# A change to a kernel

A Trainium2 kernel in raw Bass. Each change is traced through the code before it is run; then its result is given, and at the end why.

## The inputs

From the reference program:

~~~python
kernel_name = 'mk_seq_preln_d1_jaxref_r4_d07f15'
_drawn_inputs = setup_inputs
def setup_inputs(seed: int=0):
    np.random.seed(seed)
    _w = jnp.asarray
    def _L0_attn_setup():
        import jax, jax.numpy as jnp
        import numpy as np
        D_MODEL = 256
        NUM_HEADS = 16
        D_HEAD = 64
        N_CTX = 512
        BATCH = 2
        SEQ = 512
        NEG = 10000000000.0
        key = jax.random.key(seed)
        kx, kk, kq, kv, ko = jax.random.split(key, 5)
        s = 1.0 / np.sqrt(D_MODEL)
        x = jax.random.normal(kx, (BATCH, SEQ, D_MODEL), dtype=jnp.float32)
        W_K = jax.random.normal(kk, (NUM_HEADS, D_HEAD, D_MODEL), dtype=jnp.float32) * s
        W_Q = jax.random.normal(kq, (NUM_HEADS, D_HEAD, D_MODEL), dtype=jnp.float32) * s
        W_V = jax.random.normal(kv, (NUM_HEADS, D_HEAD, D_MODEL), dtype=jnp.float32) * s
        W_O = jax.random.normal(ko, (D_MODEL, D_HEAD * NUM_HEADS), dtype=jnp.float32) * s
        return {'x': x, 'W_K': W_K, 'W_Q': W_Q, 'W_V': W_V, 'W_O': W_O}
    _L0_attn_in = _L0_attn_setup()
    def _L0_ffn_setup():
        import jax, jax.numpy as jnp
        import numpy as np
        NUM_EXPERTS = 8
        TOP_K = 2
        D_MODEL = 256
        EXPERT_CAP = 128
        B, S = (4, 512)
        key = jax.random.key(seed)
        ks = jax.random.split(key, 4)
        scale = 1.0 / np.sqrt(D_MODEL)
        x = jax.random.normal(ks[0], (B, S, D_MODEL), dtype=jnp.float32)
        gate_w = jax.random.normal(ks[1], (D_MODEL, NUM_EXPERTS), dtype=jnp.float32) * scale
        w1 = jax.random.normal(ks[2], (NUM_EXPERTS, D_MODEL, EXPERT_CAP), dtype=jnp.float32) * scale
        b1 = jnp.zeros((NUM_EXPERTS, EXPERT_CAP), dtype=jnp.float32)
        w2 = jax.random.normal(ks[3], (NUM_EXPERTS, EXPERT_CAP, D_MODEL), dtype=jnp.float32) * (1.0 / np.sqrt(EXPERT_CAP))
        b2 = jnp.zeros((NUM_EXPERTS, D_MODEL), dtype=jnp.float32)
        return {'x': x, 'gate_w': gate_w, 'w1': w1, 'b1': b1, 'w2': w2, 'b2': b2}
    _L0_ffn_in = _L0_ffn_setup()
    _d = {'L0_attn_x': _L0_attn_in['x'], 'L0_attn_W_K': _L0_attn_in['W_K'], 'L0_attn_W_Q': _L0_attn_in['W_Q'], 'L0_attn_W_V': _L0_attn_in['W_V'], 'L0_attn_W_O': _L0_attn_in['W_O'], 'L0_ffn_gate_w': _L0_ffn_in['gate_w'], 'L0_ffn_w1': _L0_ffn_in['w1'], 'L0_ffn_b1': _L0_ffn_in['b1'], 'L0_ffn_w2': _L0_ffn_in['w2'], 'L0_ffn_b2': _L0_ffn_in['b2']}
    _x0 = _d['L0_attn_x']
    _d['L0_attn_x'] = jax.random.normal(jax.random.fold_in(jax.random.key(seed), 1), (8, 512, 256), dtype=_x0.dtype)
    del _x0
    return _d
def setup_inputs(seed=0):
    import zlib
    import numpy as np
    out = dict(_drawn_inputs(seed))
    spreads = {'L0_ffn_b1': (0.0, 0.1), 'L0_ffn_b2': (0.0, 0.1)}
    factors = {}
    for name, (base, spread) in spreads.items():
        noise = np.random.default_rng([zlib.crc32(name.encode()), seed]).standard_normal(out[name].shape)
        drawn = base * np.exp(spread * noise) if base else spread * noise
        out[name] = jnp.asarray(drawn.astype(out[name].dtype))
    for name, factor in factors.items():
        out[name] = (out[name] * factor).astype(out[name].dtype)
    return out
~~~

## The kernel

This version passes the check below. Parts that the changes do not touch are left out, as marked.

~~~python
from contextlib import ExitStack
import itertools
import concourse.bass as bass
from concourse import mybir
ALU = mybir.AluOpType
ACT = mybir.ActivationFunctionType
AX = mybir.AxisListType
F32 = mybir.dt.float32
F32R = mybir.dt.float32r
I32 = mybir.dt.int32
U32 = mybir.dt.uint32
P = 128
# ... lines 13 to 18 left out
def need(eng, sem, count):
    if count > 0:
        eng.wait_ge(sem, count)
def build_layer(nc, x, wq_t, wk_t, wv_t, wo_t, gate_w, w1, b1_t, w2, b2, out):
    NB, SEQ, D = x.shape
    F = wq_t.shape[1]
    NE, _, CAP = w1.shape
    DH = 64
    NH = F // DH
    NPAIR = NH // 2
    NT = SEQ // P
    NC = D // P
# ... lines 31 to 33 left out
    SW = P * NT * (NT + 1) // 2
    WSZ = NC * F
    NS = NSPARSE
# ... lines 37 to 40 left out
    PT_AT = {0: 0, 1: 512, 3: 896, 2: 1024}
# ... lines 42 to 85 left out
    GB = 2 * P
    REGION = NS * SEQ + GB
# ... lines 88 to 97 stand in the diff
        def bank(name):
            return ctx.enter_context(nc.psum_tensor(name, [P, BANK], F32))
        def sem(name):
            return ctx.enter_context(nc.semaphore(name))
# ... lines 102 to 108 stand in the diff
        s_sb = sb("s_sb", [P, 2, SW])
        pt_sb = sb("pt_sb", [P, 2, 2, SW])
# ... lines 111 to 113 left out
        earlier = sb("earlier", [P, P], F32R)
        ones = sb("ones", [P, 1], F32R)
        bn_parts = sb("bn_parts", [P, NT, 6])
        bn_mv = sb("bn_mv", [P, NT, 2])
# ... lines 118 to 120 left out
        euler = sb("euler", [P, 1])
# ... lines 122 to 129 stand in the diff
        mv_moe = sb("mv_moe", [P, NT, 2])
# ... lines 131 to 134 left out
        before = sb("before", [P, NE, NE])
# ... lines 136 to 141 left out
        tok_w = sb("tok_w", [P, NB, NT])
        counts = sb("counts", [P, 33])
# ... lines 144 to 150 stand in the diff
            return w_part(i, part)[:, a * SEQ:(a + 1) * SEQ]
# ... lines 152 to 158 left out
        w1_both = w_split[:, 4 * WSZ:6 * WSZ].rearrange("p (r n) -> p r n", r=2)
        w2_both = w_split[:, 2 * WSZ:4 * WSZ].rearrange("p (r n) -> p r n", r=2)
# ... lines 161 to 166 stand in the diff
        b2_raw = spare[:, 768:768 + D]
        h_sb = [s_sb[:, r, 0:SEQ] for r in range(2)]
        h_sel = [pt_sb[:, 1, r, 0:SEQ] for r in range(2)]
        xmT = zT[:, :, 0:NC, :]
# ... lines 171 to 182 stand in the diff
                return spare
# ... lines 184 to 193 left out
        up_bank = [kq_bank, pt_bank[0]]
# ... lines 195 to 197 left out
        xgT_bank = sc_bank[0:2]
        hg_bank = [kq_bank[:, 0:GB], sc_bank[2][:, 0:GB]]
# ... lines 200 to 204 left out
        d_small = sem("d_small")
        d_w1, d_w2, d_b2, d_b2lo = sem("d_w1"), sem("d_w2"), sem("d_b2"), sem("d_b2lo")
        d_dup = sem("d_dup")
        d_out = sem("d_out")
# ... lines 209 to 215 left out
        sc_ready, sc_masked = sem("sc_ready"), sem("sc_masked")
        exp_done, inv_done, p_ready = sem("exp_done"), sem("inv_done"), sem("p_ready")
        pt_ready, pt_copied = sem("pt_ready"), sem("pt_copied")
# ... lines 219 to 223 left out
        d_scatter = sem("d_scatter")
        helper_step = sem("helper_step")
        tab_step = sem("tab_step")
        d_pad = sem("d_pad")
        gates_hi, gates_lo, pick_ready = sem("gates_hi"), sem("gates_lo"), sem("pick_ready")
        moe_w_hi, zero_set = sem("moe_w_hi"), sem("zero_set")
        w1_lo, w2_lo, b2_lo = sem("moe_w1_lo"), sem("moe_w2_lo"), sem("moe_b2_lo")
# ... lines 231 to 256 stand in the diff
            if unit[0:2] == ("mxt", NB - 1):
# ... lines 258 to 263 left out
        def x_tiles(b, t, n):
            return x_sb[:, (b * NT + t) * D:(b * NT + t + n) * D]
        block = ctx.enter_context(nc.Block())
        @block.sync
        def _(sp):
# ... lines 269 to 275 left out
            def duplicate(pair):
                sp.wait_ge(kq_lo, 2 * pair + 1)
                need(sp, d_dup, 32 * pair)
                for head, (src, dst) in enumerate(((0, 64), (64, 0))):
                    sp.dma_start(k_dup[dst:dst + 64, pair % 2, head, :, :].bitcast(F32),
                                 k_dup[src:src + 64, pair % 2, head, :, :].bitcast(F32)).then_inc(d_dup, 16)
            duplicate(0)
            sp.wait_ge(w_lo, 2)
            for c in range(2):
# ... lines 285 to 296 stand in the diff
            for a in range(NT):
                sp.dma_start(w1_raw[:, a, :].rearrange("p (e c h) -> p e c h", e=2, c=NC),
                             w1[2 * a:2 * a + 2].rearrange("e (c p) h -> p e c h", p=P)).then_inc(d_w1, 16)
# ... lines 300 to 311 stand in the diff
                sp.dma_start(w2_raw[:, a, :].rearrange("p (e d) -> p e d", e=2),
                             w2[2 * a:2 * a + 2].rearrange("e p d -> p e d")).then_inc(d_w2, 16)
# ... lines 314 to 357 stand in the diff
            pool.memset(minus_half[:, :], -0.5).then_inc(const_set, 1)
# ... lines 359 to 364 left out
            pool.affine_select(out=ident[:, :], in_=ident[:, :], compare_op=ALU.not_equal, fill=1.0,
                               base=0, pattern=[[-1, P]], channel_multiplier=1).then_inc(const_set, 1)
            pool.affine_select(out=mask[:, SEQ - P:SEQ], in_=mask[:, SEQ - P:SEQ], compare_op=ALU.is_ge,
# ... lines 368 to 373 stand in the diff
                pool.wait_ge(pool_step, b + 1)
                pool.tensor_tensor(rstd[:, :], var_eps[:, :], minus_half[:, :], ALU.pow).then_inc(rstd_ready, 1)
            def rsqrt_moe(b):
                pool.wait_ge(ln_moe_step, 2 * b + 2)
                pool.tensor_scalar(var_moe[:, :], mv_moe[:, :, 1], EPS, None, ALU.add).then_inc(moe_pool_step, 1)
# ... lines 379 to 381 left out
            def shift(b):
# ... lines 383 to 397 left out
            def scatter(r, sent):
# ... lines 399 to 405 stand in the diff
                    pool.wait_ge(moe_w_hi, a // 2 + 1)
                    pool.tensor_tensor(w_quarter(2, 1, a), w1_raw[:, a, :],
                                       w_quarter(2, 0, a).bitcast(F32), ALU.subtract).then_inc(w1_lo, 1)
            def w2_low(parts):
                for a in parts:
                    pool.wait_ge(moe_w_hi, a // 2 + 3)
                    pool.tensor_tensor(w_quarter(1, 1, a), w2_raw[:, a, :],
                                       w_quarter(1, 0, a).bitcast(F32), ALU.subtract).then_inc(w2_lo, 1)
# ... lines 414 to 416 left out
            for b in range(NB):
                for h in range(NH):
# ... lines 419 to 422 left out
                    if h == 6 and b == 0:
                        pool.iota(counts[:, 0:32].bitcast(I32), [[1, 32]], base=0, channel_multiplier=0)\
                            .then_inc(const_set, 1)
                        pool.iota(counts[:, 32:33].bitcast(I32), [[0, 1]], base=0, channel_multiplier=1)\
                            .then_inc(const_set, 1)
                    if h in SENT_IN and 0 <= b - 2 < NS:
                        scatter(b - 2, SENT_IN[h])
                    if h == 9 and b > 0:
                        rsqrt_moe(b - 1)
# ... lines 432 to 434 left out
                        w2_low(W2_LO_IN[h])
# ... lines 436 to 482 stand in the diff
                act.wait_ge(landed, count)
                act.activation(dst, src, ACT.Copy).then_inc(done, 1)
            def attention_weight_hi(i, count=16):
                weight_hi(w_raw[i], w_part(i, 0).rearrange("p (c f) -> p c f", c=2), d_w[i], count, w_hi)
            def xnt_hi(unit, bank=aux_bank):
                act.wait_ge(aux_ready, aux_at[unit] + 1)
                act.activation(unit_parts(unit)[:, 0, unit[2], :], bank[:, :], ACT.Copy).then_inc(xn_hi, 1)
            def take_unit(unit, bank=aux_bank):
                kind, b, n = unit
# ... lines 492 to 527 left out
            def z_part(pair):
                act.wait_ge(z_ready, pair + 1)
                need(act, aux_ready, z_used(pair % NPAIR, pair // NPAIR))
                act.activation(zT[:, 0, pair % HALF, :], z_bank[:, :], ACT.Copy).then_inc(z_hi, 1)
            def gate_exp(r):
                act.wait_ge(route_step, routed(r, HEAD))
# ... lines 534 to 540 stand in the diff
# ... lines 541 to 560 left out
            for b in range(NB):
                for h in range(NH):
# ... lines 563 to 591 left out
                    if head == 0:
                        for t in range(NT):
# ... lines 594 to 608 stand in the diff
                act.activation(hg_parts[j % 2][0], hg[j % 2], ACT.Copy).then_inc(hg_hi, 1)
            def use_gelu():
                act.activation(var_eps[:, 0:1], b1_sb[:, 0:1], ACT.Gelu)
            last_head, last_pair = NH * NB - 1, NPAIR * NB - 1
# ... lines 613 to 622 stand in the diff
                act.wait_ge(selT_made, m + 1)
                for t in range(NT):
                    act.activation(selT[m][32 * t:32 * t + 32, t * P:(t + 1) * P],
                                   selT_bank[32 * t:32 * t + 32, 0:P], ACT.Copy).then_inc(selT_ready, 1)
            def normalise_moe(t):
# ... lines 628 to 640 stand in the diff
                    selT_copy(0)
                if j in NORM_IN:
# ... lines 643 to 647 left out
            for m in range(ND):
                for e in range(NE):
# ... lines 650 to 656 stand in the diff
                    act.activation(h_hi[e % 2], h_sel[e % 2], ACT.Copy).then_inc(h_hi_ready, 1)
# ... lines 658 to 660 left out
        def _(dve):
# ... lines 662 to 689 left out
            def normalise(b):
# ... lines 691 to 697 stand in the diff
# ... lines 698 to 700 left out
# ... lines 701 to 707 stand in the diff
                parts, u = unit_parts(unit), unit[2]
                dve.wait_ge(xn_hi, split_at[unit] + 1)
                dve.tensor_tensor(parts[:, 1, u, :], bank[:, :], parts[:, 0, u, :].bitcast(F32),
                                  ALU.subtract).then_inc(aux_free, 1)
# ... lines 712 to 759 left out
                def link(ins):
                    step[0] += 1
                    ins.then_inc(route_step, 1)
                    dve.wait_ge(route_step, step[0])
# ... lines 764 to 795 left out
            def select(r, part=None):
# ... lines 797 to 812 left out
                else:
                    need(dve, selT_made, r - NS)
                    link(dve.tensor_scalar(sel_pad[:, :, 0:2 * NE].rearrange("p t (r e) -> p t r e", r=2),
                                           rank.unsqueeze(2).broadcast_to([P, NT, 2, NE]), 1.5, None, ALU.is_lt))
            def token_weights(r):
                link = linker(r, WEIGHTS)
                chosen = sel[:, :, :].bitcast(F32) if r < NS else sel_pad[:, :, 0:NE]
                link(dve.tensor_tensor(gate[:, :, :], gate[:, :, :], chosen, ALU.mult))
                link(dve.tensor_reduce(tok_w[:, r, :], gate[:, :, :], AX.X, ALU.add))
            def take_places(r):
                n = aux_at["places", r, 0]
                dve.wait_ge(aux_ready, n + 1)
                dve.tensor_tensor(logit[:, :, :], place_part[:, 0:NT, :], base[:, :].unsqueeze(1).broadcast_to(tile_bc),
                                  ALU.add).then_inc(route_step, 1)
                dve.wait_ge(route_step, routed(r, SELECT) + 1)
                dve.tensor_tensor(base[:, :], base[:, :], place_part[:, NT, :], ALU.add).then_inc(aux_free, 1)
            def slots(r):
                link = linker(r, SLOTS, 1)
                at = logit[:, :, :]
                dve.wait_ge(aux_free, aux_at["places", r, 0] + 1)
                link(dve.tensor_tensor(at, at, sel[:, :, :].bitcast(F32), ALU.mult))
# ... lines 834 to 840 stand in the diff
                dve.tensor_scalar(earlier[:, :], mask[:, SEQ - P:SEQ], 0.0, None, ALU.is_lt).then_inc(helper_step, 1)
                dve.tensor_scalar(ones[:, :], mask[:, 0:1], 0.0, None, ALU.is_equal).then_inc(helper_step, 1)
                dve.wait_ge(helper_step, 3)
# ... lines 844 to 850 stand in the diff
                    dve.wait_ge(tab_step, done[0])
                def room(at, *shape):
                    size = 1
                    for n in shape:
                        size *= n
                    space = spare[:, at:at + size]
                    return space if len(shape) == 1 else space.rearrange("p (a b) -> p a b", b=shape[1])
                expert, block_no, channel = counts[:, 0:NE], counts[:, 0:NBLK], counts[:, 32:33]
                most = NS * SEQ // GB
                number, limit, blocks, first, end = (room(32 * i, n) for i, n in
# ... lines 861 to 870 stand in the diff
                    link(dve.tensor_scalar(limit, counts[:, 0:most], float(GB), None, ALU.mult))
                    link(dve.tensor_tensor(over, number.unsqueeze(2).broadcast_to([P, NE, most]),
# ... lines 873 to 888 left out
                if part == 3:
                    link(dve.tensor_scalar(owner, owner, float(NE - 1), None, ALU.min))
                    link(dve.tensor_copy(tab_exp, owner))
                    link(dve.tensor_copy(tab_end, base[:, :]))
                    link(dve.tensor_scalar(hot[:, 0:1], channel, float(NE), None, ALU.subtract))
# ... lines 894 to 911 stand in the diff
# ... lines 912 to 922 left out
            for b in range(NB):
                for h in range(NH):
# ... lines 925 to 967 left out
                    if b == 0 and h == 8:
                        weight_lo(gate_raw[:, :, :], gates_w[:, :, 0, :], gates_w[:, :, 1, :], gates_hi, 1, gates_lo)
                    if b == NB - 1 and h in TABLES_IN:
# ... lines 971 to 992 stand in the diff
# ... lines 993 to 1007 left out
                if j == LOGITS_BESIDE + 2:
# ... lines 1009 to 1015 stand in the diff
                for t in range(NT):
# ... lines 1017 to 1033 stand in the diff
                    last = dve.scalar_tensor_tensor(
                        x_tiles(NS + m, t, 1), y_bank[t // 2][:, (t % 2) * D:(t % 2) * D + D],
                        tok_w[:, NS + m, t:t + 1], x_tiles(NS + m, t, 1), ALU.mult, ALU.add)
                    if t % 2 == 1:
                        last.then_inc(res_ready, 1)
            for m in range(ND):
                for e in range(NE):
# ... lines 1041 to 1060 left out
                        select(NS + 1)
# ... lines 1062 to 1068 stand in the diff
                terms = [(s[i], v[j]) for s, v in pairs for i, j in ((0, 0), (0, 1), (1, 0))]
                for n, (s, v) in enumerate(terms):
                    last = pe.matmul(out_ap, s, v, start=(n == 0), stop=(n == len(terms) - 1))
                return last
# ... lines 1073 to 1181 left out
            for b in range(NB):
                for h in range(NH):
# ... lines 1184 to 1226 left out
                        k_or_q(pair + 1, wq, 1)
# ... lines 1228 to 1248 stand in the diff
                need(pe, yg_ready, j - 1)
                for s in range(2):
                    y = yg_bank[j % 2][:, s * D:(s + 1) * D]
                    pe.matmul(y, block_hot[:, j:j + 1].broadcast_to([P, P]), b2s[0], start=True, stop=False)
                    parts = [hg_parts[j % 2][r][:, s * P:(s + 1) * P] for r in range(2)]
# ... lines 1254 to 1314 left out
            def down(n):
                m, e = n // NE, n % NE
                pe.wait_ge(h_lo_ready, n + 1)
                for t in range(NT):
# ... lines 1319 to 1324 left out
                    for i, j in ((0, 0), (0, 1), (1, 0)):
                        last = pe.matmul(y, h[i], w2s[j][:, e, :], start=False,
# ... lines 1327 to 1332 stand in the diff
# ... lines 1333 to 1368 left out
~~~

## The check

Each version is built for the chip and then run in the instruction-level simulator with its race detector on. The run must end, and the outputs must be finite and agree with the reference within bounds. A version can fail by a data race, a semaphore race, a deadlock, NaN or inf, wrong values, a read of memory that it has not written, or a refusal by the build. The simulator fills memory that was never written with NaN and refuses most reads of bytes that still belong to an earlier tile. The race detector takes semaphore waits and drains, with what follows from them, as order. Queue order serves between TensorE's matmuls and transposes, except in the row-tile case below; on another engine it does not order a compute instruction's write after an earlier compute instruction's read, whatever the distance. It also counts as data races, when nothing orders them, two engines on one PSUM bank and 32-partition quadrant, reads included; two matmuls from different row tiles of one tiling mode into one bank and quadrant; and two Pool instructions in which different Q7 cores both read or both write the same 16 partitions, the cores being counted from each operand's start partition. A wait on an engine's compute instruction covers its earlier compute instructions. Most reads of SBUF or PSUM bytes last written under another tensor's name are refused, padding included.

## Change 1, to the kernel above

~~~diff
--- before.py
+++ after.py
@@ -88,10 +88,12 @@
     NBLK = 2 * NS * SEQ // GB + NE - 1
     SPARE_ROWS = (NE - 1) * GB
     NROWS = NE * REGION + SPARE_ROWS
-    NXG = NYG = 4
-    TAB, TAB_ALL = 21, 30
-    xs = nc.dram_tensor("grouped_x", [NROWS, D], F32, kind="Internal").ap()
-    ys = nc.dram_tensor("grouped_y", [NBLK * GB, D], F32, kind="Internal").ap()
+    NXG, NYG, NROUTE = 4, 10, 14
+    TAB, TAB_ALL = 21, 24
+    xs = nc.dram_tensor("grouped_x", [NROWS, D + 1], F32, kind="Internal").ap()
+    ys = nc.dram_tensor("token_y", [2 * NS * SEQ + GB, D], F32, kind="Internal").ap()
+    def weight_slot(e):
+        return 4 * e - (15 if e >= 4 else 0)
     with ExitStack() as ctx:
         def sb(name, shape, dt=F32):
             return ctx.enter_context(nc.sbuf_tensor(name, shape, dt))
@@ -102,7 +104,7 @@
         x_sb = sb("x_sb", [P, NB * NT * D])
         w_split = sb("w_split", [P, 4 * 2 * WSZ], F32R)
         xnT = sb("xnT", [P, 2, 2, NC, SEQ], F32R)
-        xn = sb("xn", [P, NT, D])
+        xn = sb("xn", [P, NT, D + 1])
         k_dup = sb("k_dup", [P, 2, 2, 2, SEQ], F32R)
         q_stk = sb("q_stk", [P, 2, 2, SEQ], F32R)
         v_sb = sb("v_sb", [P, NT, F])
@@ -122,8 +124,9 @@
         neg_max = sb("neg_max", [P, 2, NT])
         row_sum = sb("row_sum", [P, 2, NT])
         row_inv = sb("row_inv", [P, 2, NT])
-        b1_sb = sb("b1_sb", [P, NE])
-        b1_now = sb("b1_now", [P, 2])
+        b1_sb = sb("b1_sb", [P, weight_slot(NE - 1) + 1])
+        pad_route = sb("pad_route", [P, 2], I32)
+        route = sb("route", [P, NROUTE, 2], U32)
         gate_raw = sb("gate_raw", [P, NC, NE])
         gates_w = sb("gates_w", [P, NC, 2, NE], F32R)
         pick = sb("pick", [P, NE], F32R)
@@ -144,7 +147,7 @@
         base = sb("base", [P, NE])
         place = sb("place", [P, 2, NT])
         tab_int = sb("tab_int", [P, 2 * NBLK + NE], I32)
-        index = sb("index", [P, NS, NT, 2], U32)
+        index = sb("index", [P, NT, 2], U32)
         def w_part(i, part):
             return w_split[:, (2 * i + part) * WSZ:(2 * i + part + 1) * WSZ]
         def w_quarter(i, part, a):
@@ -161,6 +164,7 @@
         b2s = [w_part(0, 0)[:, r * D:(r + 1) * D] for r in range(2)]
         selT = [w_part(0, 0)[:, 2 * D + r * SEQ:2 * D + (r + 1) * SEQ] for r in range(2)]
         block_hot = earlier[:, 0:NBLK]
+        tab_slot = counts[:, 0:NBLK].bitcast(I32)
         tab_row, tab_exp, tab_end = (tab_int[:, i * NBLK:(i + 1) * NBLK if i < 2 else 2 * NBLK + NE] for i in range(3))
         w1_raw = w2_raw = v_sb[:, :, 0:SEQ]
         spare = xn[:, :, :].rearrange("p t d -> p (t d)")
@@ -171,12 +175,14 @@
         h_hi = [k_dup[:, 0, r, 0, :] for r in range(2)]
         h_lo = [k_dup[:, 0, r, 1, :] for r in range(2)]
         xg = [xnT[:, 1, i // 2, i % 2, :].bitcast(F32) for i in range(NXG)]
-        xgT = [[k_dup[:, 1, i, r, :] for r in range(2)] for i in range(2)]
+        xgT = [s_sb[:, i, SEQ:2 * SEQ] for i in range(2)]
         hg_parts = [[q_stk[:, 1, i, r * GB:(r + 1) * GB] for r in range(2)] for i in range(2)]
-        w1_now = [q_stk[:, 0, i, :] for i in range(2)]
+        w1_now = [s_sb[:, i, 2 * SEQ:2 * SEQ + NC * CAP] for i in range(2)]
         done_pt = pt_sb[:, 0, :, :].rearrange("p a n -> p (a n)")
         hg = [done_pt[:, i * GB:(i + 1) * GB] for i in range(2)]
-        yg = [done_pt[:, 2 * GB + i * 2 * D:2 * GB + (i + 1) * 2 * D] for i in range(NYG)]
+        yg = ([done_pt[:, 2 * GB + i * 2 * D:2 * GB + (i + 1) * 2 * D] for i in range(4)]
+              + [v_sb[:, t, SEQ:2 * SEQ] for t in range(NT)] + [pt_sb[:, 1, r, SEQ:2 * SEQ] for r in range(2)])
+        v_flat = v_sb[:, :, :].rearrange("p t f -> p (t f)")
         got = [v_sb[:, 2 * i:2 * i + 2, :].rearrange("p a n -> p (a n)") for i in range(2)]
         def rank_space(r):
             if r >= NS:
@@ -231,26 +237,27 @@
         d_xg = [sem(f"d_xg{i}") for i in range(NXG)]
         d_yg = [sem(f"d_yg{i}") for i in range(NYG)]
         w1_copied = sem("w1_copied")
-        xgT_ready, xgT_hi, xgT_lo = sem("xgT_ready"), sem("xgT_hi"), sem("xgT_lo")
+        xgT_ready, xgT_copied = sem("xgT_ready"), sem("xgT_copied")
+        d_w1_raw = sem("d_w1_raw")
+        pad_set, route_set = sem("pad_route_set"), sem("route_set")
         hg_up, hg_ready, hg_hi, hg_lo = sem("hg_up"), sem("hg_ready"), sem("hg_hi"), sem("hg_lo")
         yg_down, yg_ready = sem("yg_down"), sem("yg_ready")
         d_got = [sem(f"d_got{i}") for i in range(2)]
-        d_last = [sem(f"d_last{t}") for t in range(NT)]
         got_sum, got_used = sem("got_sum"), sem("got_used")
         up_ready, h_ready, mask_ready = sem("up_ready"), sem("h_ready"), sem("mask_ready")
         h_sel_ready, h_hi_ready, h_lo_ready = sem("h_sel_ready"), sem("h_hi_ready"), sem("h_lo_ready")
         y_ready, res_ready = sem("y_ready"), sem("res_ready")
         selT_made, selT_ready = sem("selT_made"), sem("selT_ready")
         GATES_BESIDE, COMPARE_BESIDE, SELECT_BESIDE, WEIGHTS_BESIDE = 1, 2, (3, 4), 8
-        STATS_BESIDE, RSQRT_IN, NORM_IN, MXT_IN, LOGITS_BESIDE = (5, 6, 7), 8, (11, 12, 13, 14), (17, 19), 22
+        STATS_BESIDE, RSQRT_IN, NORM_IN, MXT_IN, LOGITS_BESIDE = (5, 6, 7), 5, (13, 14, 15, 16), (19, 21), 24
         SELT_IN = 6
         GATES_AT, SELECT_AT, SELT_AT = 0, 1, 3
-        COMBINE_AT = {(0, 4): 0, (0, 7): 1, (1, 2): 2, (1, 5): 3, (1, 7): 4}
-        TABLES_IN = (6, 7, 8, 9, 10, 11)
+        COMBINE_AT = {(0, 5): 0, (0, 7): 1, (1, 1): 2, (1, 3): 3, (1, 5): 4, (1, 6): 5}
+        TABLES_IN = (6, 7, 8, 9, 10)
         W1_HI_IN, W2_HI_IN = {10: 0, 11: 1}, {13: 0, 14: 1}
         W1_LO_IN, W2_LO_IN = {11: (0, 1), 12: (2, 3)}, {13: (0, 1), 14: (2, 3)}
-        SENT = list(itertools.product(range(NT), range(2)))
-        SENT_IN = {3: SENT[0:3], 4: SENT[3:6], 5: SENT[6:8]}
+        SENT = [(t, k) for k in range(2) for t in range(NT)]
+        SENT_IN = {3: SENT[0:4], 4: SENT[4:6], 5: SENT[6:8]}
         def divides_on_pool(b, h):
             return not (b == 0 and h < 2)
         def unit_parts(unit):
@@ -285,12 +292,22 @@
                 sp.dma_start(w_raw[3][:, c, :].rearrange("p (g d) -> p g d", g=NG // 2),
                              wo_t[c * (F // 2):(c + 1) * (F // 2), :].rearrange("(g p) d -> p g d", p=P))\
                   .then_inc(d_w[3], 16)
-            sp.dma_start(b1_sb[:, :], b1_t).then_inc(d_small, 16)
+            for e in (0, 4):
+                first = weight_slot(e)
+                sp.dma_start(b1_sb[:, first:first + 13:4].unsqueeze(2), b1_t[:, e:e + 4].unsqueeze(2),
+                             allow_slow_non_contiguous=True)\
+                  .then_inc(d_small, 16)
             sp.dma_start(gate_raw[:, :, :], gate_w.rearrange("(c p) e -> p c e", p=P)).then_inc(d_small, 16)
             duplicate(1)
             for b in range(2, NB):
                 sp.dma_start(x_tiles(b, 0, NT).rearrange("p (t d) -> p t d", t=NT),
                              x[b].rearrange("(t p) d -> p t d", p=P)).then_inc(d_x, 16)
+            sp.wait_ge(pad_set, 1)
+            no_token = pad_route[:, :].bitcast(F32).unsqueeze(2)
+            for i in range(NE - 1):
+                at = NE * REGION + i * GB
+                sp.dma_start(xs[at:at + GB, D:D + 1].rearrange("(s p) d -> p s d", p=P), no_token,
+                             allow_slow_non_contiguous=True).then_inc(d_pad, 16)
             for pair in range(2, NPAIR * NB - 2):
                 duplicate(pair)
             sp.wait_ge(z_ready, NPAIR * (NB - 1) + HALF)
@@ -300,12 +317,15 @@
             duplicate(NPAIR * NB - 2)
             zeros = mask[:, 0:D]
             sp.wait_ge(tab_step, TAB)
-            sp.dma_start(xs[NE * REGION:NROWS, :].rearrange("(s p) d -> p s d", p=P),
+            sp.dma_start(xs[NE * REGION:NROWS, 0:D].rearrange("(s p) d -> p s d", p=P),
                          zeros.unsqueeze(1).broadcast_to([P, SPARE_ROWS // P, D])).then_inc(d_pad, 16)
             for e in range(NE):
                 end = sp.value_load(tab_end[0:1, e:e + 1], min_val=e * REGION, max_val=e * REGION + NS * SEQ)
-                sp.dma_start(xs[bass.ds(end, GB), :].rearrange("(s p) d -> p s d", p=P),
+                sp.dma_start(xs[bass.ds(end, GB), 0:D].rearrange("(s p) d -> p s d", p=P),
                              zeros.unsqueeze(1).broadcast_to([P, 2, D])).then_inc(d_pad, 16)
+                sp.dma_start(xs[bass.ds(end, GB), D:D + 1].rearrange("(s p) d -> p s d", p=P), no_token,
+                             allow_slow_non_contiguous=True)\
+                  .then_inc(d_pad, 16)
             duplicate(NPAIR * NB - 1)
             for a in range(NT):
                 sp.wait_ge(w1_lo, a + 1)
@@ -314,44 +334,61 @@
             def load_block(j):
                 row = sp.value_load(tab_row[0:1, j:j + 1], min_val=0, max_val=NROWS - GB)
                 need(sp, xgT_ready, j - NXG + 1)
-                sp.dma_start(xg[j % NXG], xs[bass.ds(row, GB), :].rearrange("(p s) d -> p (s d)", s=2))\
-                  .then_inc(d_xg[j % NXG], 16)
-            def store_block(j):
-                sp.wait_ge(yg_ready, j + 1)
-                sp.dma_start(ys[j * GB:(j + 1) * GB, :].rearrange("(p s) d -> p (s d)", s=2), yg[j % NYG])\
-                  .then_inc(d_yg[j % NYG], 16)
+                sp.dma_start(xg[j % NXG].rearrange("p (s d) -> p s d", s=2),
+                             xs[bass.ds(row, GB), 0:D].rearrange("(p s) d -> p s d", s=2)).then_inc(d_xg[j % NXG], 16)
+                if j >= NROUTE:
+                    old = j - NROUTE
+                    sp.wait_ge(d_yg[old % NYG], 32 * (old // NYG + 1))
+                sp.dma_start(route[:, j % NROUTE, :].bitcast(F32).unsqueeze(2),
+                             xs[bass.ds(row, GB), D:D + 1].rearrange("(p s) d -> p s d", s=2),
+                             allow_slow_non_contiguous=True).then_inc(d_xg[j % NXG], 16)
+            def load_w1_again(parts):
+                for a in parts:
+                    sp.wait_ge(w2_lo, a + 1)
+                    for i in range(2):
+                        sp.dma_start(w1_raw[:, a, i * NC * CAP:(i + 1) * NC * CAP].rearrange("p (c h) -> p c h", c=NC),
+                                     w1[a + 4 * i].rearrange("(c p) h -> p c h", p=P)).then_inc(d_w1_raw, 16)
             sp.wait_ge(d_scatter, 16 * 2 * NT * NS)
-            sp.wait_ge(d_pad, 16 * (NE + 1))
+            sp.wait_ge(d_pad, 16 * (3 * NE))
             sp.wait_ge(kq_ready, 2 * NPAIR * NB)
             for j in range(NXG):
                 load_block(j)
+            load_w1_again((0, 1))
             sp.wait_ge(zero_set, 1)
             for t in range(NT):
                 sp.dma_start(b2_raw[32 * t:32 * t + NE, :], b2).then_inc(d_b2, 16)
+            load_w1_again((2, 3))
             sp.wait_ge(b2_lo, 1)
             for t in range(NT):
                 sp.dma_start(b2s[0][32 * t + NE:32 * t + 2 * NE, :].bitcast(F32),
                              b2s[1][32 * t:32 * t + NE, :].bitcast(F32)).then_inc(d_b2lo, 16)
-            load_block(NXG)
-            for j in range(NBLK):
-                if j + NXG + 1 < NBLK:
-                    load_block(j + NXG + 1)
-                store_block(j)
+            for j in range(NXG, NBLK):
+                load_block(j)
             def store_result(b):
                 sp.dma_start(out[b].rearrange("(t p) d -> p t d", p=P),
                              x_tiles(b, 0, NT).rearrange("p (t d) -> p t d", t=NT)).then_inc(d_out, 16)
-            for b in range(NS - 1):
-                if b == 3:
+            def load_results(r):
+                need(sp, got_used, r - 1)
+                for k in range(2):
+                    at = (k * NS + r) * SEQ
+                    sp.dma_start(got[r % 2][:, k * NT * D:(k + 1) * NT * D].rearrange("p (t d) -> p t d", t=NT),
+                                 ys[at:at + SEQ, :].rearrange("(t p) d -> p t d", p=P)).then_inc(d_got[r % 2], 16)
+            for i in range(NYG):
+                sp.wait_ge(d_yg[i], 32 * len(range(i, NBLK, NYG)))
+            load_results(0)
+            load_results(1)
+            for r in range(NS):
+                sp.wait_ge(got_used, r + 1)
+                if r + 2 < NS:
+                    load_results(r + 2)
+                store_result(r)
+                if r == 2:
                     sp.wait_ge(res_ready, 2)
                     store_result(NS)
-                sp.wait_ge(got_used, b + 1)
-                store_result(b)
-            sp.wait_ge(res_ready, 4)
-            store_result(NS + 1)
             for u in range(2):
-                sp.wait_ge(got_used, NS + u)
-                sp.dma_start(out[NS - 1][u * 2 * P:(u + 1) * 2 * P, :].rearrange("(t p) d -> p t d", p=P),
-                             x_tiles(NS - 1, 2 * u, 2).rearrange("p (t d) -> p t d", t=2)).then_inc(d_out, 16)
+                sp.wait_ge(res_ready, 3 + u)
+                sp.dma_start(out[NB - 1][u * 2 * P:(u + 1) * 2 * P, :].rearrange("(t p) d -> p t d", p=P),
+                             x_tiles(NB - 1, 2 * u, 2).rearrange("p (t d) -> p t d", t=2)).then_inc(d_out, 16)
             sp.wait_ge(d_out, 16 * (NB + 1))
         @block.gpsimd
         def _(pool):
@@ -368,6 +405,7 @@
                                fill=-NEG, base=0, pattern=[[-1, P]], channel_multiplier=1).then_inc(const_set, 1)
             pool.affine_select(out=before[:, :, :], in_=before[:, :, :], compare_op=ALU.is_ge, fill=0.0,
                                base=-1, pattern=[[1, NE], [-1, NE]], channel_multiplier=0).then_inc(const_set, 1)
+            pool.iota(pad_route[:, :], [[P, 2]], base=2 * NS * SEQ, channel_multiplier=1).then_inc(pad_set, 1)
             def rsqrt(b):
                 pool.wait_ge(ln_step, 2 * b + 2)
                 pool.tensor_scalar(var_eps[:, :], bn_mv[:, :, 1], EPS, None, ALU.add).then_inc(pool_step, 1)
@@ -399,7 +437,12 @@
                 if sent[0] == SENT[0]:
                     pool.wait_ge(route_step, routed(r, SLOTS))
                 for t, k in sent:
-                    pool.indirect_dma_start(xs, bass.IndirectOffsetOnAxis(ap=index[:, r, t, k:k + 1], axis=0),
+                    if t == 0:
+                        need(pool, d_scatter, 16 * NT * (2 * r + k))
+                        pool.iota(xn[:, :, D:D + 1].bitcast(I32), [[P, NT], [0, 1]], base=(k * NS + r) * SEQ,
+                                  channel_multiplier=1).then_inc(route_set, 1)
+                        pool.wait_ge(route_set, 2 * r + k + 1)
+                    pool.indirect_dma_start(xs, bass.IndirectOffsetOnAxis(ap=index[:, t, k:k + 1], axis=0),
                                             xn[:, t, :], None).then_inc(d_scatter, 16)
             def w1_low(parts):
                 for a in parts:
@@ -436,47 +479,19 @@
                     if h == 14 and b == NB - 1:
                         pool.wait_ge(aux_ready, aux_at["mxt", NB - 2, 1] + 1)
                         pool.memset(b2_raw, 0.0).then_inc(zero_set, 1)
-            def block_weights(j):
-                e = pool.value_load(tab_exp[0:1, j:j + 1], min_val=0, max_val=NE - 1)
-                if j == 0:
-                    pool.wait_ge(sc_ready, 3 * (NH * NB - 2))
-                    pool.wait_ge(w1_lo, 4)
-                need(pool, hg_up, j - 1)
-                need(pool, hg_ready, j - 1)
-                pool.tensor_copy(b1_now[:, j % 2:j % 2 + 1], b1_sb[:, bass.ds(e, 1)])
-                pool.tensor_copy(w1_now[j % 2].rearrange("p (r n) -> p r n", r=2),
-                                 w1_both[:, :, bass.ds(e * (NC * CAP), NC * CAP)]).then_inc(w1_copied, 1)
-            def hidden_lo(j):
-                pool.wait_ge(hg_hi, j + 1)
-                pool.tensor_tensor(hg_parts[j % 2][1], hg[j % 2], hg_parts[j % 2][0].bitcast(F32), ALU.subtract)\
-                    .then_inc(hg_lo, 1)
+            def block_scatter(j):
+                pool.wait_ge(yg_ready, j + 1)
+                pool.wait_ge(d_xg[j % NXG], 32 * (j // NXG + 1))
+                for i in range(2):
+                    pool.indirect_dma_start(ys, bass.IndirectOffsetOnAxis(ap=route[:, j % NROUTE, i:i + 1], axis=0),
+                                            yg[j % NYG][:, i * D:(i + 1) * D], None).then_inc(d_yg[j % NYG], 16)
             pool.wait_ge(moe_w_hi, 5)
             pool.tensor_tensor(b2s[1], b2_raw, b2s[0].bitcast(F32), ALU.subtract).then_inc(b2_lo, 1)
-            pool.wait_ge(tab_step, TAB)
-            block_weights(0)
-            block_weights(1)
-            hidden_lo(0)
             for j in range(NBLK):
-                if j + 2 < NBLK:
-                    block_weights(j + 2)
-                if j + 1 < NBLK:
-                    hidden_lo(j + 1)
+                block_scatter(j)
                 if j == RSQRT_IN:
                     rsqrt_moe(NB - 1)
                     shift(NB - 1)
-            def gather(r):
-                need(pool, got_used, r - 1)
-                for t in range(NT):
-                    for k in range(2):
-                        at = (k * NT + t) * D
-                        pool.indirect_dma_start(got[r % 2][:, at:at + D], None, ys,
-                                                bass.IndirectOffsetOnAxis(ap=index[:, r, t, k:k + 1], axis=0))\
-                            .then_inc(d_last[t] if r == NS - 1 else d_got[r % 2], 16)
-            pool.wait_ge(tab_step, TAB_ALL)
-            for i in range(NYG):
-                pool.wait_ge(d_yg[i], 16 * len(range(i, NBLK, NYG)))
-            for r in range(NS):
-                gather(r)
         @block.scalar
         def _(act):
             def weight_hi(src, dst, landed, count, done):
@@ -534,7 +549,7 @@
                 act.activation(gate[:, :, :], logit[:, :, :], ACT.Exp).then_inc(route_exp, 1)
             def prepare_experts(b, h):
                 if b == 0 and h == 7:
-                    weight_hi(gate_raw[:, :, :], gates_w[:, :, 0, :], d_small, 32, gates_hi)
+                    weight_hi(gate_raw[:, :, :], gates_w[:, :, 0, :], d_small, 48, gates_hi)
                     for t in range(NT):
                         r = slice(32 * t, 32 * t + 32)
                         last = act.activation(pick[r, :], ident[r, 32 * t:32 * t + NE], ACT.Copy)
@@ -594,15 +609,19 @@
                             take_unit(("v0", 0, t), start_bank[t % 2])
                         attention_weight_hi(3, 32)
                     prepare_experts(b, h)
-            def xg_hi(j):
-                act.wait_ge(xgT_ready, j + 1)
+            slots = []
+            def block_weights(j):
+                slots.append(act.value_load(tab_slot[0:1, j:j + 1], min_val=0, max_val=weight_slot(NE - 1)))
+                if j < 2:
+                    act.wait_ge(pt_ready, 3 * (NH * NB - 1 + j))
+                    act.wait_ge(d_w1_raw, 16 * NE)
                 need(act, hg_up, j - 1)
-                act.activation(xgT[j % 2][0], xgT_bank[j % 2][:, :], ACT.Copy).then_inc(xgT_hi, 1)
+                act.activation(w1_now[j % 2], v_flat[:, bass.ds(slots[j] * (NC * CAP), NC * CAP)], ACT.Copy)\
+                   .then_inc(w1_copied, 1)
             def hidden(j):
                 act.wait_ge(hg_up, j + 1)
-                act.wait_ge(w1_copied, j + 1)
                 need(act, hg_lo, j - 1)
-                act.activation(hg[j % 2], hg_bank[j % 2], ACT.Gelu, bias=b1_now[:, j % 2:j % 2 + 1])\
+                act.activation(hg[j % 2], hg_bank[j % 2], ACT.Gelu, bias=b1_sb[:, bass.ds(slots[j], 1)])\
                    .then_inc(hg_ready, 1)
                 act.wait_ge(hg_ready, j + 1)
                 need(act, yg_down, j - 1)
@@ -613,10 +632,11 @@
             z_part(last_pair - 1)
             pt_copy(last_head, 0)
             pt_copy(last_head, 1)
-            xg_hi(0)
+            act.wait_ge(tab_step, TAB_ALL)
+            block_weights(0)
             pt_copy(last_head, 2)
-            xg_hi(1)
             use_gelu()
+            block_weights(1)
             z_part(last_pair)
             hidden(0)
             def selT_copy(m):
@@ -628,13 +648,13 @@
                 act.wait_ge(shift_ready, 1)
                 act.wait_ge(b2_lo, 1)
                 act.wait_ge(route_step, routed(NS, SELECT))
-                last = act.activation(xn[:, t, :], x_tiles(NB - 1, t, 1), ACT.Identity,
+                last = act.activation(xn[:, t, 0:D], x_tiles(NB - 1, t, 1), ACT.Identity,
                                       bias=shift_moe[:, t:t + 1], scale=rstd_moe[:, t:t + 1])
                 if t == NT - 1:
                     last.then_inc(xm_ready, 1)
             for j in range(NBLK):
                 if j + 2 < NBLK:
-                    xg_hi(j + 2)
+                    block_weights(j + 2)
                 if j + 1 < NBLK:
                     hidden(j + 1)
                 if j == SELT_IN + 1:
@@ -650,7 +670,7 @@
                     n = m * NE + e
                     act.wait_ge(up_ready, n + 1)
                     need(act, h_sel_ready, n - 1)
-                    act.activation(h_sb[e % 2], up_bank[e % 2][:, :], ACT.Gelu, bias=b1_sb[:, e:e + 1])\
+                    act.activation(h_sb[e % 2], up_bank[e % 2][:, :], ACT.Gelu, bias=b1_sb[:, weight_slot(e):weight_slot(e) + 1])\
                        .then_inc(h_ready, 1)
                     act.wait_ge(h_sel_ready, n + 1)
                     need(act, y_ready, n - 1)
@@ -691,7 +711,7 @@
                 dve.wait_ge(rstd_ready, b + 1)
                 need(dve, d_scatter, 16 * 2 * NT * min(max(b - 2, 0), NS))
                 for t in range(NT):
-                    last = dve.tensor_scalar(xn[:, t, :], x_tiles(b, t, 1), bn_mv[:, t, 0:1],
+                    last = dve.tensor_scalar(xn[:, t, 0:D], x_tiles(b, t, 1), bn_mv[:, t, 0:1],
                                              rstd[:, t:t + 1], ALU.subtract, ALU.mult)
                 last.then_inc(xn_ready, 1)
             def normalise_moe(b):
@@ -701,7 +721,7 @@
                 else:
                     dve.wait_ge(d_scatter, 16 * 2 * NT * NS)
                 for t in range(NT):
-                    last = dve.tensor_scalar(xn[:, t, :], x_tiles(b, t, 1), mv_moe[:, t, 0:1],
+                    last = dve.tensor_scalar(xn[:, t, 0:D], x_tiles(b, t, 1), mv_moe[:, t, 0:1],
                                              rstd_moe[:, t:t + 1], ALU.subtract, ALU.mult)
                 last.then_inc(xm_ready, 1)
             def xnt_lo(unit, bank=aux_bank):
@@ -834,7 +854,8 @@
                 link(dve.tensor_reduce(place[:, 0, :], at, AX.X, ALU.max))
                 link(dve.tensor_reduce(place[:, 1, :], at, AX.X, ALU.add))
                 link(dve.tensor_tensor(place[:, 1, :], place[:, 1, :], place[:, 0, :], ALU.subtract))
-                link(dve.tensor_copy(index[:, r, :, :].rearrange("p t k -> p k t"), place[:, :, :]))
+                need(dve, d_scatter, 16 * 2 * NT * r)
+                link(dve.tensor_copy(index[:, :, :].rearrange("p t k -> p k t"), place[:, :, :]))
             def constants():
                 dve.wait_ge(const_set, 11)
                 dve.tensor_copy(counts[:, :], counts[:, :].bitcast(I32)).then_inc(helper_step, 1)
@@ -844,7 +865,7 @@
                 dve.tensor_scalar(base[:, :], counts[:, 0:NE], float(REGION), None, ALU.mult).then_inc(helper_step, 1)
                 dve.wait_ge(helper_step, 4)
             def block_tables(part):
-                done = [(0, 5, 10, 15, TAB, 26)[part]]
+                done = [(0, 5, 10, 15, TAB)[part]]
                 def link(ins):
                     done[0] += 1
                     ins.then_inc(tab_step, 1)
@@ -861,10 +882,6 @@
                                                      enumerate((NE, most, NE, NE, NE)))
                 owner, passed, hot = room(160, NBLK), room(224, NBLK), room(288, 2)
                 over, ahead, past = room(320, NE, most), room(448, NE, NE), room(512, NBLK, NE)
-                start, shift, jump = room(32, NE), room(96, NE), room(0, NE - 1)
-                row, move = room(320, NS * NT * 2), room(384, NS * NT * 2)
-                beyond = room(512, NS * NT * 2, NE - 1)
-                where = index[:, :, :, :].rearrange("p b t k -> p (b t k)")
                 if part == 0:
                     dve.wait_ge(d_scatter, 16 * 2 * NT * NS)
                     link(dve.scalar_tensor_tensor(number, expert, -float(REGION), base[:, :], ALU.mult, ALU.add))
@@ -894,18 +911,9 @@
                     link(dve.tensor_scalar(past[:, :, 0], owner, channel, None, ALU.is_equal))
                     link(dve.scalar_tensor_tensor(block_hot, owner, hot[:, 0:1], past[:, :, 0], ALU.is_equal, ALU.add))
                 if part == 4:
-                    link(dve.tensor_scalar(start, expert, float(REGION), None, ALU.mult))
-                    link(dve.scalar_tensor_tensor(shift, first, float(GB), start, ALU.mult, ALU.subtract))
-                    link(dve.tensor_tensor(jump, shift[:, 1:NE], shift[:, 0:NE - 1], ALU.subtract))
-                    link(dve.tensor_copy(row, where))
-                    link(dve.tensor_tensor(beyond, row.unsqueeze(2).broadcast_to([P, NS * NT * 2, NE - 1]),
-                                           start[:, 1:NE].unsqueeze(1).broadcast_to([P, NS * NT * 2, NE - 1]), ALU.is_ge))
-                if part == 5:
-                    link(dve.tensor_tensor(beyond, beyond, jump.unsqueeze(1).broadcast_to([P, NS * NT * 2, NE - 1]),
-                                           ALU.mult))
-                    link(dve.tensor_reduce(move, beyond, AX.X, ALU.add))
-                    link(dve.tensor_tensor(row, row, move, ALU.add))
-                    link(dve.tensor_copy(where, row))
+                    link(dve.tensor_scalar(past[:, :, 1], owner, 3.5, -15.0, ALU.is_gt, ALU.mult))
+                    link(dve.scalar_tensor_tensor(passed, owner, 4.0, past[:, :, 1], ALU.mult, ALU.add))
+                    link(dve.tensor_copy(tab_slot, passed))
             dve.wait_ge(d_x0, 16)
             stats(0)
             normalise(0)
@@ -971,22 +979,31 @@
                         block_tables(TABLES_IN.index(h))
                     if b == NB - 1 and h == 11:
                         normalise_moe(b - 1)
-            def xg_lo(j):
-                dve.wait_ge(xgT_hi, j + 1)
-                dve.tensor_tensor(xgT[j % 2][1], xgT_bank[j % 2][:, :], xgT[j % 2][0].bitcast(F32), ALU.subtract)\
-                   .then_inc(xgT_lo, 1)
+            def xg_copy(j):
+                if j < 2:
+                    dve.wait_ge(pt_ready, 3 * (NH * NB - 1 + j))
+                dve.wait_ge(xgT_ready, j + 1)
+                need(dve, hg_up, j - 1)
+                dve.tensor_copy(xgT[j % 2], xgT_bank[j % 2][:, :]).then_inc(xgT_copied, 1)
+            def hidden_lo(j):
+                dve.wait_ge(hg_hi, j + 1)
+                dve.tensor_tensor(hg_parts[j % 2][1], hg[j % 2], hg_parts[j % 2][0].bitcast(F32), ALU.subtract)\
+                   .then_inc(hg_lo, 1)
             def block_output(j):
                 dve.wait_ge(yg_down, j + 1)
-                need(dve, d_yg[j % NYG], 16 * (j // NYG))
+                need(dve, d_yg[j % NYG], 32 * (j // NYG))
                 dve.tensor_copy(yg[j % NYG], yg_bank[j % 2][:, :]).then_inc(yg_ready, 1)
             last_pair = NPAIR * NB - 1
             z_part(last_pair - 1)
-            xg_lo(0)
-            xg_lo(1)
+            xg_copy(0)
+            xg_copy(1)
             z_part(last_pair)
+            hidden_lo(0)
             for j in range(NBLK):
                 if j + 2 < NBLK:
-                    xg_lo(j + 2)
+                    xg_copy(j + 2)
+                if j + 1 < NBLK:
+                    hidden_lo(j + 1)
                 if j == 0:
                     for u in range(2):
                         add_output(("o1", NB - 1, u), end_bank[u])
@@ -1009,7 +1026,7 @@
                     route_head(NB - 1)
             def combine(r):
                 parts = got[r % 2]
-                dve.wait_ge(d_got[r % 2], 16 * 2 * NT * (r // 2 + 1))
+                dve.wait_ge(d_got[r % 2], 32 * (r // 2 + 1))
                 dve.tensor_tensor(parts[:, 0:NT * D], parts[:, 0:NT * D], parts[:, NT * D:2 * NT * D], ALU.add)\
                    .then_inc(got_sum, 1)
                 dve.wait_ge(got_sum, r + 1)
@@ -1017,17 +1034,6 @@
                     last = dve.scalar_tensor_tensor(x_tiles(r, t, 1), parts[:, t * D:(t + 1) * D], tok_w[:, r, t:t + 1],
                                                     x_tiles(r, t, 1), ALU.mult, ALU.add)
                 last.then_inc(got_used, 1)
-            def combine_last(r):
-                parts = got[r % 2]
-                for t in range(NT):
-                    first, second = (parts[:, (k * NT + t) * D:(k * NT + t + 1) * D] for k in range(2))
-                    dve.wait_ge(d_last[t], 16 * 2)
-                    dve.tensor_tensor(first, first, second, ALU.add).then_inc(got_sum, 1)
-                    dve.wait_ge(got_sum, r + 1 + t)
-                    last = dve.scalar_tensor_tensor(x_tiles(r, t, 1), first, tok_w[:, r, t:t + 1], x_tiles(r, t, 1),
-                                                    ALU.mult, ALU.add)
-                    if t % 2 == 1:
-                        last.then_inc(got_used, 1)
             def result(m, tiles):
                 dve.wait_ge(y_ready, NE * (m + 1))
                 for t in tiles:
@@ -1062,7 +1068,6 @@
                     if (m, e) in COMBINE_AT:
                         combine(COMBINE_AT[m, e])
             result(ND - 1, range(NT))
-            combine_last(NS - 1)
         @block.tensor
         def _(pe):
             def split_product(out_ap, pairs):
@@ -1228,21 +1233,21 @@
                     if h % 2 == 1 and pair + 2 < NPAIR * NB:
                         k_or_q(pair + 2, wk, 0)
             def block_transposes(j):
-                pe.wait_ge(d_xg[j % NXG], 16 * (j // NXG + 1))
-                need(pe, xgT_lo, j - 1)
+                pe.wait_ge(d_xg[j % NXG], 32 * (j // NXG + 1))
+                need(pe, xgT_copied, j - 1)
                 for c in range(NC):
                     for s in range(2):
                         last = pe.transpose(xgT_bank[j % 2][:, c * GB + s * P:c * GB + (s + 1) * P],
                                             xg[j % NXG][:, s * D + c * P:s * D + (c + 1) * P], ident[:, :])
                 last.then_inc(xgT_ready, 1)
             def block_up(j):
-                pe.wait_ge(xgT_lo, j + 1)
+                pe.wait_ge(xgT_copied, j + 1)
                 pe.wait_ge(w1_copied, j + 1)
                 need(pe, hg_ready, j - 1)
-                split_product(hg_bank[j % 2],
-                              [([w1_now[j % 2][:, (r * NC + c) * CAP:(r * NC + c + 1) * CAP] for r in range(2)],
-                                [xgT[j % 2][r][:, c * GB:(c + 1) * GB] for r in range(2)]) for c in range(NC)])\
-                    .then_inc(hg_up, 1)
+                for c in range(NC):
+                    last = pe.matmul(hg_bank[j % 2], w1_now[j % 2][:, c * CAP:(c + 1) * CAP],
+                                     xgT[j % 2][:, c * GB:(c + 1) * GB], start=(c == 0), stop=(c == NC - 1))
+                last.then_inc(hg_up, 1)
             def block_down(j):
                 expert = pe.value_load(tab_exp[0:1, j:j + 1], min_val=0, max_val=NE - 1)
                 pe.wait_ge(hg_lo, j + 1)
@@ -1327,6 +1332,7 @@
                                          stop=(e == NE - 1 and t % 2 == 1 and i == 1))
                 last.then_inc(y_ready, 1)
             pe.wait_ge(hg_ready, NBLK)
+            pe.wait_ge(w1_lo, 4)
             pe.wait_ge(pick_ready, 1)
             pe.wait_ge(z_lo, NPAIR * NB)
             pe.wait_ge(aux_free, aux_at["o1", NB - 1, 1] + 1)
~~~

### Trace

1. The hunks in diff order.
   - Constants: `NYG` becomes 10, `NROUTE` is 14, `TAB_ALL` is 24. `xs` rows grow to D+1 words, `ys` becomes `token_y`, and `weight_slot` is new.
   - SBUF: `xn` is [P,4,257], `b1_sb` has 14 columns, `pad_route` and `route` are new, `b1_now` is gone, `index` has one copy.
   - Aliases: `tab_slot` lies in `counts`, `xgT` and `w1_now` in `s_sb`, and yg 4 to 9 in `v_sb` and `pt_sb`.
   - Semaphores: `xgT_copied`, `d_w1_raw`, `pad_set`, `route_set`, ten `d_yg`, and no `d_last`.
   - Schedule constants for the tail, tables and scatters change.
   - SP: two b1 loads, pad routes, the `route` load, W1 reload, direct result loads, new store order.
   - Pool: pad iota, token iota, `block_scatter`. Block weights and gathers leave.
   - ACT: `d_small` 48, `block_weights`, dynamic Gelu bias, `xn[:, t, 0:D]`, slotted dense bias.
   - DVE: xn slices, an index wait, table part 4, `xg_copy`, `hidden_lo`, `combine`.
   - PE: new waits, fp32 up-projection, `w1_lo` wait.

2. Sizes. `COMBINE_AT` names results 0 to 5, so NS=6, ND=2, NBLK=24+7=31 and SW=1280. The tensor sizes change by +16 (xn), +24 (b1), -8 (b1_now), +8 (pad), +112 (route) and -160 (index) bytes, a net of -8. Space likely closes.

3. Slots: do they name the reloaded weights? `weight_slot` gives 0,4,8,12,1,5,9,13. The load of `w1[a + 4 * i]` lands at flat column a*1024+i*256, which is slot 4a+i. For e=0 that is slot 0, for e=3 slot 12, for e=7 slot 13. The strided bias slices `0:13:4` and `1:14:4` match them. Columns of `b1_sb` between slots stay unwritten and no real slot names them. Two bias loads and the gate load make 48, as `weight_hi` waits.

4. Tables. The starts are 0,5,10,15,21 and part 4 has three links, reaching 24. Owner 7 gives 28-15=13, the right slot. `tab_slot` overwrites columns 0 to 30 of `counts`, and `channel` is column 32. Each link waits for its own completion, so the later `normalise_moe` write to the scratch is ordered. ACT waits `TAB_ALL` before its first `value_load`, and PE's `tab_exp` load in `block_down(0)` follows `w1_copied`, hence the tables.

5. Does the flattened `xn` break its overlays? The scratch ends at 512+31*8=760. `b2_raw` is 768:1024, now touching `xn[:, 2, 0:D]` at words 768 and 769. The last normalisation waits `b2_lo` for every t, so those reads are over. The memset waits for the transposes of batch 6. The uses of `rank_space` are left out.

6. Scatter of r. The iota at t=0 waits `d_scatter` 64*(2r+k), so the previous four row DMAs have landed. For r=0,k=0 the count is 0, for r=2,k=1 it is 320, for r=5,k=1 it is 704. `route_set` then reaches 2r+k+1 before the DMA. Token ids are (k*6+r)*512+t*128+p, the rows that `load_results` reads. DVE's normalisations write only words 0:D.
   `index` reuse waits 128*r, and the Pool consumer waits for SLOTS of r. Could this wait deadlock? The place of `slots` in the head loop is left out. The visible scatter runs in batch r+2, while slots of r need the MoE-normalised rows of r.

7. Pads: `d_pad` gets 7+1+16=24 DMAs, matching 3*NE. Spare rows and each tail get zeros in 0:D and a number in column D. `pad_route` holds 6144+128s+p, at most 6399, inside `ys` with 6400 rows. Every row a block loads is therefore written.

8. Block loads: two DMAs per block raise `d_xg` by 32. PE, for j=0, 15 and 30, waits 32, 128 and 256. Loading j+4 waits `xgT_ready`, which follows PE's wait on both DMAs. Route slot 14 reuses 0 after `d_yg[0]` is 32, slot 24 waits `d_yg[0]` at 64, and slot 30 waits `d_yg[6]` at 64. The Trainium skill's "DMA: Bandwidth & Descriptors" warns about shared counts in flight; here block j+10's scatter follows DVE's wait on block j's full count.

9. Row order. Block load gives partition p rows 2p+s, `route[:, slot, i]` has the same form, and `yg[:, i*D:(i+1)*D]` is half i. Source and target agree.
   Are target rows unique? Within one scatter, real ids are distinct and pads come from at most 256 successive offsets, so they are distinct too. That meets the same skill page's rule on repeated indices.
   Across blocks the pad rows do repeat: two unused blocks both write 6144 to 6399, and no wait orders scatter 29 against 30. This is a genuine write-write overlap. No result is read from it, since `load_results` ends at row 6143, so values cannot suffer. It remains the one opening for a race report.

10. Reused SBUF. xgT is `s_sb` columns 512:1024, w1_now 1024:1280, `h_sb` 0:512, all disjoint. First writes wait `pt_ready` 381 and 384, the end of the transposes of heads 126 and 127. yg 0 to 3 end at word 2560 of `done_pt`. yg 4 to 7 use the upper half of `v_sb`, away from W1. yg 8 and 9 use `pt_sb` 512:1024, away from `h_sel`. DVE writes them after `yg_down`, so PE's z reads are over.

11. W1 reload waits `w2_lo` a+1, and Pool's subtraction followed `moe_w_hi`, so both readers of the old rows are done. ACT waits 128 on `d_w1_raw`, eight DMAs. SP reaches loads 2,3 after `zero_set`, and none of that needs `block_weights(0)`, so no cycle appears.

12. Tail loop. ACT's `w1_now` and DVE's `xgT` wait `hg_up` j-1. `hidden_lo(j)` follows `hg_hi`, which follows `yg_down` j-1. For j=0, 15, 30 the buffers alternate properly. Block 10 is the first output needing a Pool scatter. Pool stalls after scatter 5 until DVE's statistics at j=7, which need no scatter, so it resumes. fp32 operands on both sides of the up-projection are consistent.
   The Gelu bias at a register offset is a [P,1] pointer operand. The Trainium skill does not say that a register address is barred there.

13. Results. `got` loads wait every `d_yg`: block 0, 10, 20, 30 gives 128 for i=0, others 96. Both loads make 32 per use. Load 2 waits `got_used` 1. Stores number 6+1+2=9, matching `NB + 1`. `res_ready` ends at 4. SP's stop at r=2 needs result 0, whose place is left out.

14. Weighing. Counts, slots, aliases and row mapping all agree, and no value fault or cycle was found. The riskiest new access is the token-addressed scatter into `ys`. Its useful rows are closed by `sp.wait_ge(d_yg[i], 32 * len(range(i, NBLK, NYG)))`. The repeated pad rows stay unordered, and a detector that resolves indirect rows would report them as a data race. The forecast leans to a pass, with that race as the main alternative.

Verdict before the run: it passes the check (chance of passing: 62 in 100).

### Result

The version failed with a data race.

~~~text
RaceCondition: Single-core race (core 0)
WRITE(token_y) without proper synchronization with prior op WRITE(token_y) that updates d_yg3 to 32, but this WRITE only waited on d_yg3 >= 0. Both are SDMA packets (numbered per (queue, engine) ring, over the whole run, in the order their producers registered them): prior is packet #55 on SWDGE queue 0 (qPoolDynamic) engine 0; current is packet #60 on SWDGE queue 0 (qPoolDynamic) engine 13: different SDMA engines of one queue, and nothing but a waited semaphore orders packets across engines. Remedy: wait the earlier DMA's semaphore before issuing the later one, or keep every packet of one des [cut]
Prior Instruction I-2277 :  PL DMACopy out=[dt.float32@token_y_set:[[256, 6400], [1, 256]]] in=[dt.float32@pt_sb_set+2304:[[5120, 128], [1, 256]], dt.uint32@route_set+7:[[28, 128], [1, 1]], R[Pool_last_index_2275]] queue=qPoolDynamic mode=Copy oob_is_err=True cce_op=AluOpType.bypass single_packet=False ant_dge_precooked=False  update:S[d_yg3]+=16
Current Instruction I-2305 :  PL DMACopy out=[dt.float32@token_y_set:[[256, 6400], [1, 256]]] in=[dt.float32@v_sb_set+2560:[[4096, 128], [1, 256]], dt.uint32@route_set+12:[[28, 128], [1, 1]], R[Pool_last_index_2303]] queue=qPoolDynamic mode=Copy oob_is_err=True cce_op=AluOpType.bypass single_packet=False ant_dge_precooked=False  update:S[d_yg6]+=16
~~~

## Trying a fix

Step 9 found it: pad rows repeat across blocks. Offsets 2304 and `route` 7 name block 3, half 1; 2560 and 12 name block 6, half 0, likely two experts' tails. Both scatters name rows from 6144, unordered. Every tail and spare block needs its own rows.

~~~diff
--- before.py
+++ after.py
@@ -89,8 +89,8 @@
     SPARE_ROWS = (NE - 1) * GB
     NROWS = NE * REGION + SPARE_ROWS
-    NXG, NYG, NROUTE = 4, 10, 14
+    NXG, NYG, NROUTE = 4, 10, 2 * NE - 1
     TAB, TAB_ALL = 21, 24
     xs = nc.dram_tensor("grouped_x", [NROWS, D + 1], F32, kind="Internal").ap()
-    ys = nc.dram_tensor("token_y", [2 * NS * SEQ + GB, D], F32, kind="Internal").ap()
+    ys = nc.dram_tensor("token_y", [2 * NS * SEQ + NROUTE * GB, D], F32, kind="Internal").ap()
     def weight_slot(e):
         return 4 * e - (15 if e >= 4 else 0)
@@ -126,5 +126,4 @@
         row_inv = sb("row_inv", [P, 2, NT])
         b1_sb = sb("b1_sb", [P, weight_slot(NE - 1) + 1])
-        pad_route = sb("pad_route", [P, 2], I32)
         route = sb("route", [P, NROUTE, 2], U32)
         gate_raw = sb("gate_raw", [P, NC, NE])
@@ -304,8 +303,9 @@
                              x[b].rearrange("(t p) d -> p t d", p=P)).then_inc(d_x, 16)
             sp.wait_ge(pad_set, 1)
-            no_token = pad_route[:, :].bitcast(F32).unsqueeze(2)
+            def no_token(group):
+                return route[:, group, :].bitcast(F32).unsqueeze(2)
             for i in range(NE - 1):
                 at = NE * REGION + i * GB
-                sp.dma_start(xs[at:at + GB, D:D + 1].rearrange("(s p) d -> p s d", p=P), no_token,
+                sp.dma_start(xs[at:at + GB, D:D + 1].rearrange("(s p) d -> p s d", p=P), no_token(i),
                              allow_slow_non_contiguous=True).then_inc(d_pad, 16)
             for pair in range(2, NPAIR * NB - 2):
@@ -324,5 +324,5 @@
                 sp.dma_start(xs[bass.ds(end, GB), 0:D].rearrange("(s p) d -> p s d", p=P),
                              zeros.unsqueeze(1).broadcast_to([P, 2, D])).then_inc(d_pad, 16)
-                sp.dma_start(xs[bass.ds(end, GB), D:D + 1].rearrange("(s p) d -> p s d", p=P), no_token,
+                sp.dma_start(xs[bass.ds(end, GB), D:D + 1].rearrange("(s p) d -> p s d", p=P), no_token(NE - 1 + e),
                              allow_slow_non_contiguous=True)\
                   .then_inc(d_pad, 16)
@@ -406,5 +406,6 @@
             pool.affine_select(out=before[:, :, :], in_=before[:, :, :], compare_op=ALU.is_ge, fill=0.0,
                                base=-1, pattern=[[1, NE], [-1, NE]], channel_multiplier=0).then_inc(const_set, 1)
-            pool.iota(pad_route[:, :], [[P, 2]], base=2 * NS * SEQ, channel_multiplier=1).then_inc(pad_set, 1)
+            pool.iota(route[:, :, :].bitcast(I32), [[2 * P, NROUTE], [P, 2]], base=2 * NS * SEQ,
+                      channel_multiplier=1).then_inc(pad_set, 1)
             def rsqrt(b):
                 pool.wait_ge(ln_step, 2 * b + 2)
~~~

Fifteen groups of 256 numbers, 6144 to 9983, give each expert tail and spare region separate rows of `ys`. Their source shares `route`: loads overwrite it only after `d_pad` reaches 384, and 15 slots cost the 8 bytes that `pad_route` frees. Slot reuse moves to blocks 15 and 30, behind `d_yg[0]` at 32 and `d_yg[5]` at 64. Unused blocks likely load distinct spare regions, but those table lines are left out. A later fault in the tail may have been hidden. Chance of passing: 80 in 100.

The patched version passed the check.

The pass confirms that separate pad rows remove the reported race and that no second fault was hidden; the version was not run on a chip. It cures the fault by giving every expert tail and every spare region its own rows of `ys`, and it adds no wait between scatters. It gives up 3584 more rows of `ys`. That the reported blocks are expert tails, and that unused blocks load distinct spare regions, was guessed at left-out table lines.

## Why change 1 failed

The deciding rule is in the message and the Trainium skill's "DMA: Bandwidth & Descriptors": sharing one queue does not order writes on different DMA engines, and here nothing had waited for the earlier scatter's semaphore. Before the change `store_block` wrote `ys[j * GB:(j + 1) * GB, :]`, so no two blocks shared a row and no order between their writes was needed.

Only the checker objects: `load_results` ends at row 6143, so no overlapped row is read (on a chip, not run).

The trace in hindsight. Step 9 found the mechanism, "the pad rows do repeat", but tied it to "two unused blocks", 29 and 30. Every expert's tail gets the same numbers through the loop that writes `no_token` at `end`, and step 7 had already listed those tails. With NS=6 the eight experts share 6144 rows, an average of three blocks each, so overlaps between low-numbered blocks were to be expected.

Step 14 then let the pass rest on the detector perhaps not resolving indirect rows, and step 9 on the values being unread. The stated check fails a version for a data race, and it makes no exception for bytes that nothing reads later. Nothing printed exempted indirect writes, and step 9 itself had found no ordering wait. The forecast should have been a failure with a data race.

Step 8 also speaks of "Route slot 14" and slots 24 and 30. In the failing version `route` has only 14 slots, 0 to 13; these are block numbers, and block 14 reuses slot 0. The waits quoted there are right for that version.

To carry over. When padding rows in several indirect scatters carry destination numbers, check that the numbers are distinct across all scatters in flight, not only within one, or that a semaphore wait separates them. Discarded rows still count as a race in this check.
